# A change to a kernel

A Trainium2 kernel in raw Bass for eight cores. Each change is traced through the code before it is run; then its result is given, and at the end why.

## The inputs

From the reference program:

~~~python
kernel_name = 'mk_adj_ffn_d1_adj_r2_beff75'
_drawn_inputs = setup_inputs
def setup_inputs(seed: int=0):
    np.random.seed(seed)
    _w = jnp.asarray
    def _rec_inputs():
        import jax
        import jax.numpy as jnp
        _gk = jax.random.key(seed)
        x = -0.0002928 + 1 * jax.random.normal(jax.random.fold_in(_gk, 1), (4096, 256), jnp.float32)
        _a = jax.random.bernoulli(jax.random.fold_in(_gk, 2), 0.000488281, (4096, 4096))
        _a = jnp.logical_or(_a, jnp.swapaxes(_a, -1, -2))
        _a = jnp.logical_or(_a, jnp.eye(4096, dtype=bool))
        _af = _a.astype(jnp.float32)
        _af = _af * jax.random.uniform(jax.random.fold_in(_gk, 3), (4096, 4096), jnp.float32, 0.05, 5.41998)
        adj = _af
        return (x, adj)
    x, adj = _rec_inputs()
    def _L0_gnn_setup():
        import jax, jax.numpy as jnp
        import numpy as np
        N = 4096
        D = 256
        EPS = 1e-12
        key = jax.random.key(seed)
        k1, k2 = jax.random.split(key)
        cur = jax.random.normal(k1, (N, D), dtype=jnp.float32)
        incidence_m = jax.random.normal(k2, (N, N), dtype=jnp.float32)
        return {'cur': cur, 'incidence_m': incidence_m}
    _L0_gnn_all = _L0_gnn_setup()
    _L0_gnn_in = {k: v for k, v in _L0_gnn_all.items() if k in ()}
    del _L0_gnn_all
    def _L0_ffn_setup():
        import jax, jax.numpy as jnp
        import numpy as np
        MAX_THRESHOLD = 0.25
        B, S, D, E = (8, 2048, 256, 8)
        key = jax.random.key(seed)
        ks = jax.random.split(key, 5)
        scale = 1.0 / np.sqrt(D)
        return {'inputs': jax.random.normal(ks[0], (B, S, D), dtype=jnp.float32), 'W_gate': jax.random.normal(ks[1], (D, E), dtype=jnp.float32) * scale, 'b_gate': jnp.zeros((E,), dtype=jnp.float32), 'W_thr': jax.random.normal(ks[2], (D, 1), dtype=jnp.float32) * scale, 'b_thr': jnp.zeros((1,), dtype=jnp.float32), 'W_exp': jax.random.normal(ks[3], (E, D, D), dtype=jnp.float32) * scale, 'b_exp': jnp.zeros((E, D), dtype=jnp.float32)}
    _L0_ffn_all = _L0_ffn_setup()
    _L0_ffn_in = {k: v for k, v in _L0_ffn_all.items() if k in ('W_gate', 'b_gate', 'W_thr', 'b_thr', 'W_exp', 'b_exp')}
    del _L0_ffn_all
    return {'x': x, 'adj': adj, 'L0_ffn_W_gate': _L0_ffn_in['W_gate'], 'L0_ffn_b_gate': _L0_ffn_in['b_gate'], 'L0_ffn_W_thr': _L0_ffn_in['W_thr'], 'L0_ffn_b_thr': _L0_ffn_in['b_thr'], 'L0_ffn_W_exp': _L0_ffn_in['W_exp'], 'L0_ffn_b_exp': _L0_ffn_in['b_exp']}
def setup_inputs(seed=0):
    import zlib
    import numpy as np
    out = dict(_drawn_inputs(seed))
    spreads = {'L0_ffn_b_gate': (0.0, 0.1), 'L0_ffn_b_exp': (0.0, 0.1)}
    factors = {}
    for name, (base, spread) in spreads.items():
        noise = np.random.default_rng([zlib.crc32(name.encode()), seed]).standard_normal(out[name].shape)
        drawn = base * np.exp(spread * noise) if base else spread * noise
        out[name] = jnp.asarray(drawn.astype(out[name].dtype))
    for name, factor in factors.items():
        out[name] = (out[name] * factor).astype(out[name].dtype)
    return out
~~~

## The kernel

This version passes the check below. Parts that the changes do not touch are left out, as marked.

~~~python
from contextlib import ExitStack
import numpy as np
import concourse.bass as bass
import concourse.mybir as mybir
from concourse.bass_utils import run_bass_kernel_spmd
F32 = mybir.dt.float32
F32R = mybir.dt.float32r
BF16 = mybir.dt.bfloat16
ALU = mybir.AluOpType
ACT = mybir.ActivationFunctionType
AX = mybir.AxisListType
P = 128
CORES = 8
N = 4096
D = 256
E = 8
LN_EPS = 1e-5
NORM_EPS = 1e-12
MAX_THRESHOLD = 0.25
ROWS = N // CORES
G = ROWS // P
J = N // P
DH = D // P
ONES = 2
DX = D + ONES
NG = E + 1
NGP = NG + 1
PAIR = 2
PAIRS = E // PAIR
W_QUARTERS = 4
B_LOW = 32
B_ROWS = B_LOW + PAIRS
ROW_PAIR = 2
STAT = 3
SHARED = 3
JOINED = SHARED
CHUNK = 2
CHUNKS = J // CHUNK
WIDTH = CHUNK * SHARED * P
TILE = 1024
TILE_BLOCKS = TILE // P
TILES = J // TILE_BLOCKS
SIZE = [WIDTH] * CHUNKS + [TILE] * TILES
STEPS = len(SIZE)
FIRST_UNIT = [sum(SIZE[:s]) // P for s in range(STEPS + 1)]
RING = 24
ADJ_RING = 4
X_RING = 8
def place(s):
    first = FIRST_UNIT[s] % RING * P
    assert first + SIZE[s] <= RING * P
    return slice(first, first + SIZE[s])
def steps_over(s):
    return min(n for n in range(s + 1) if FIRST_UNIT[n] >= FIRST_UNIT[s + 1] - RING)
BATCHES = (tuple(range(SHARED)), (JOINED,))
EXPERTS = [(g, q) for batch in BATCHES for q in range(PAIRS) for g in batch]
LAST = len(EXPERTS) - 1
TILE_LOAD_AT = (1, 3, 5, 7)
OTHERS_LOAD_AT = 6
OWN_LOAD_AT = 10
W_LOAD_AT = (13, 15)
SIGNS_AT = (2, 4, 6, 7)
COUNT_JOINED_AT = 7
BOUND_JOINED_AT = 9
INVERSE_JOINED_AT = 11
DIAG_AT = 10
SPREAD_AT = 9
SCALE_MASK_AT = (11, 11, 13, 14)
JOIN_AT = (12, 12, 14, 15)
GATE_HIGH_AT = 8
GATE_LOW_AT = 8
B_HIGH_AT = 9
B_LOW_AT = 12
WARM_UP = 24
TURN_AT = (24, 28)
def build_program():
    nc = bass.Bass("TRN2", target_bir_lowering=False)
    x_all = nc.dram_tensor("x_all", [P, J // ROW_PAIR, D * ROW_PAIR], F32, kind="ExternalInput").ap()
    x_own = nc.dram_tensor("x_own", [P, G, D], F32, kind="ExternalInput").ap()
    adj_shared = nc.dram_tensor("adj_shared", [P, CHUNKS, WIDTH], F32, kind="ExternalInput").ap()
    adj_joined = nc.dram_tensor("adj_joined", [P, TILES, TILE], F32, kind="ExternalInput").ap()
    w_exp = nc.dram_tensor("w_exp", [P, DH, E * D], F32, kind="ExternalInput").ap()
    b_exp = nc.dram_tensor("b_exp", [PAIRS, PAIR * D], F32, kind="ExternalInput").ap()
    gate = nc.dram_tensor("gate", [P, DH, NG], F32, kind="ExternalInput").ap()
    gate_b = nc.dram_tensor("gate_b", [1, NG], F32, kind="ExternalInput").ap()
    out = nc.dram_tensor("out", [P, G, D], F32, kind="ExternalOutput").ap()
    with ExitStack() as ctx:
        def sb(name, shape, dt=F32):
            return ctx.enter_context(nc.sbuf_tensor(name, shape, dt))
        def sem(name):
            return ctx.enter_context(nc.semaphore(name))
        x_in = sb("x_in", [P, X_RING, CHUNK * D])
        adj_in = sb("adj_in", [P, ADJ_RING, WIDTH])
        adj_tile = sb("adj_tile", [P, TILES, TILE])
        xn_hi = sb("xn_hi", [P, J, DX], F32R)
        xn_lo = sb("xn_lo", [P, J, D], F32R)
        adj_hi = sb("adj_hi", [P, RING * P], F32R)
        adj_lo = sb("adj_lo", [P, RING * P], F32R)
        mask = sb("mask", [P, RING * P], F32R)
        w_hi = sb("w_hi", [P, DH, E * D], F32R)
        w_lo = sb("w_lo", [P, DH, E * D], F32R)
        scratch = sb("scratch", [P, J * P], BF16)
        idle_in = scratch[:, 0:512]
        signs = scratch
        mask_scaled = scratch[:, :].bitcast(F32)
        work = sb("work", [P, SHARED, D])
        b_in = work[:, :, :].rearrange("p g d -> p (g d)")[:, 0:PAIR * D]
        rows = b_in.rearrange("p (q i) -> p q i", q=PAIRS)
# ... lines 109 to 117 left out
        minus_half = sb("minus_half", [P, J])
# ... lines 119 to 121 left out
        count = sb("count", [P, G])
        count_least = sb("count_least", [P, G])
        inv_norm = sb("inv_norm", [P, G])
        inv_diag = sb("inv_diag", [P, P])
        degree = sb("degree", [P, G])
        inv_degree = sb("inv_degree", [P, G])
        masked_scale = sb("masked_scale", [P, G])
# ... lines 129 to 147 left out
        bank = [ctx.enter_context(nc.psum_tensor(f"bank{k}", [P, 512], F32)) for k in range(8)]
        agg = [bank[0], bank[2], bank[4], bank[6]]
        agg_m = [bank[1], bank[3], bank[5]]
# ... lines 151 to 155 left out
        FFN_BANKS = (2, 4, 5, 0, 1, 3)
        LAST_BANK = 6
        x_landed = [sem(f"x_landed{k}") for k in range(CHUNKS)]
        adj_landed = [sem(f"adj_landed{s}") for s in range(STEPS)]
        w_landed = [sem(f"w_landed{q}") for q in range(W_QUARTERS)]
# ... lines 161 to 173 left out
        xn_lo_ready = sem("xn_lo_ready")
# ... lines 175 to 184 left out
        w_hi_ready = sem("w_hi_ready")
        w_lo_ready = sem("w_lo_ready")
# ... lines 187 to 194 left out
        bounded = sem("bounded")
        inverse_joined = sem("inverse_joined")
        inverse_ready = sem("inverse_ready")
        degree_ready = sem("degree_ready")
        inv_degree_ready = sem("inv_degree_ready")
        counted = sem("counted")
        masked_scale_ready = sem("masked_scale_ready")
# ... lines 202 to 223 left out
        CONSTS = 7
        DEV_STEPS = 4
        def blocks_of(k):
            return slice(k * CHUNK, (k + 1) * CHUNK)
        def arrived(s):
            return adj_in[:, s % ADJ_RING, :] if s < CHUNKS else adj_tile[:, s - CHUNKS, :]
        def x_landing(k):
            return x_in[:, k % X_RING, :]
        def x_chunk(k):
            return x_landing(k).rearrange("p (d t) -> p t d", t=ROW_PAIR)
        def groups_of(b):
            return slice(BATCHES[b][0], BATCHES[b][-1] + 1)
        def combined_by(n):
            return PAIR * (n + 1)
        def w_place(q):
            return x_in[:, 2 * q:2 * q + 2, :].rearrange("p k e -> p (k e)")
        def w_quarter(t, q):
            h, part = divmod(q, 2)
            return t[:, h, part * TILE:(part + 1) * TILE]
        block = ctx.enter_context(nc.Block())
        @block.sync
        def _(sp):
            def load_x(k):
                if k >= X_RING:
                    sp.wait_ge(xn_lo_ready, k - X_RING + 1)
                sp.dma_start(x_landing(k), x_all[:, k, :]).then_inc(x_landed[k], 16)
            def load_adj(k):
                if k >= ADJ_RING:
                    sp.wait_ge(adj_lo_ready, k - ADJ_RING + 1)
                    sp.wait_ge(mask_ready, k - ADJ_RING + 1)
                sp.dma_start(arrived(k), adj_shared[:, k, :]).then_inc(adj_landed[k], 16)
            def load_tile(i):
                sp.dma_start(arrived(CHUNKS + i), adj_joined[:, i, :]).then_inc(adj_landed[CHUNKS + i], 16)
            def load_w(q):
                sp.wait_ge(xn_lo_ready, CHUNKS - X_RING + 2 * q + 2)
                sp.dma_start(w_place(q), w_quarter(w_exp, q)).then_inc(w_landed[q], 16)
            load_x(0)
            for k in range(CHUNKS):
                if k + 1 < CHUNKS:
                    load_x(k + 1)
                load_adj(k)
                if k in TILE_LOAD_AT:
                    load_tile(TILE_LOAD_AT.index(k))
                if k in W_LOAD_AT:
                    load_w(W_LOAD_AT.index(k))
                if k == OTHERS_LOAD_AT:
                    sp.wait_ge(b_zeroed, 1)
                    for row in (0, B_LOW):
                        sp.dma_start(b_in[row:row + PAIRS, :], b_exp).then_inc(b_landed, 16)
                    sp.wait_ge(gate_zeroed, 1)
                    sp.dma_start(gate_raw[:, :, 0:NG], gate).then_inc(gate_landed, 16)
                    sp.dma_start(gate_bias[:, :], gate_b.to_broadcast([P, NG])).then_inc(gate_b_landed, 16)
                if k == OWN_LOAD_AT:
                    sp.dma_start(x1[:, :, :], x_own).then_inc(own_landed, 16)
            for q in range(len(W_LOAD_AT), W_QUARTERS):
                load_w(q)
            for g in range(G):
                sp.wait_ge(combined, combined_by(EXPERTS.index((g, PAIRS - 1))))
                sp.dma_start(out[:, g, :], x1[:, g, :]).then_inc(stored, 16)
            sp.wait_ge(stored, 16 * G)
        @block.gpsimd
        def _(pool):
            nc.gpsimd.memset(minus_half[:, :], -0.5).then_inc(const_step, 1)
            nc.gpsimd.memset(sign_bias[:, :], -2.0 ** -120).then_inc(const_step, 1)
            nc.gpsimd.memset(ones[:, :], 1.0).then_inc(const_step, 1)
            nc.gpsimd.memset(ones_16[:, :], 1.0).then_inc(const_step, 1)
            nc.gpsimd.memset(half_16[:, 0:ONES], 0.5).then_inc(const_step, 1)
            nc.gpsimd.memset(half_16[:, ONES:2 * ONES], N / 2 / P).then_inc(const_step, 1)
            nc.gpsimd.memset(xn_hi[:, :, D:DX].bitcast(F32), 1.0).then_inc(ones_ready, 1)
            nc.gpsimd.memset(ident[:, :], 0.0)
            nc.gpsimd.memset(gate_raw[:, :, :], 0.0).then_inc(gate_zeroed, 1)
            nc.gpsimd.memset(b_in, 0.0).then_inc(b_zeroed, 1)
            def deviations(k):
                b = blocks_of(k)
                done = DEV_STEPS * k
                pool.wait_ge(stats0_done, k + 1)
                nc.gpsimd.tensor_scalar(rstd0[:, b], stats0[:, b, 2], 1 / D, LN_EPS, ALU.mult, ALU.add).then_inc(dev0_step, 1)
                nc.gpsimd.tensor_scalar(shift0[:, b], stats0[:, b, 1], -1.0, 0.0, ALU.mult, ALU.add).then_inc(dev0_step, 1)
                pool.wait_ge(dev0_step, done + 2)
                nc.gpsimd.tensor_tensor(rstd0[:, b], rstd0[:, b], minus_half[:, b], ALU.pow).then_inc(dev0_step, 1)
                pool.wait_ge(dev0_step, done + 3)
                nc.gpsimd.tensor_tensor(shift0[:, b], shift0[:, b], rstd0[:, b], ALU.mult).then_inc(dev0_step, 1)
            def b_low():
                part = b_parts[B_LOW:B_ROWS, :]
                pool.wait_ge(b_hi_ready, 1)
                pool.wait_ge(dev0_step, DEV_STEPS * (B_LOW_AT + 1))
                nc.gpsimd.tensor_tensor(part, b_in[B_LOW:B_ROWS, :], part.bitcast(F32), ALU.subtract).then_inc(b_parts_ready, 1)
                pool.wait_ge(b_parts_ready, 1)
            def pick_rows():
                pool.wait_ge(b_parts_ready, 1)
                nc.gpsimd.memset(rows, 0.0).then_inc(rows_step, 1)
                for i, row in enumerate((0, B_LOW)):
                    pool.wait_ge(rows_step, i + 1)
                    nc.gpsimd.affine_select(out=rows, in_=rows, compare_op=ALU.not_equal, fill=1.0, base=-row,
                                            pattern=[[-1, PAIRS], [0, P]], channel_multiplier=1).then_inc(rows_step, 1)
            def inverse_norms(groups):
                return nc.gpsimd.tensor_tensor(inv_norm[:, groups], count_least[:, groups],
                                               minus_half[:, 0:groups.stop - groups.start], ALU.pow)
            def inverse_deviation(g):
                pool.wait_ge(var_ready, g + 1)
                nc.gpsimd.tensor_scalar(rstd[:, g:g + 1], mean_var[:, g, 1:2], LN_EPS, None, ALU.add).then_inc(eps_added, 1)
                pool.wait_ge(eps_added, g + 1)
                nc.gpsimd.tensor_tensor(rstd[:, g:g + 1], rstd[:, g:g + 1], minus_half[:, 0:1], ALU.pow).then_inc(rstd_ready, 1)
            for k in range(CHUNKS):
                deviations(k)
                if k == 4:
                    nc.gpsimd.affine_select(out=ident[:, :], in_=ident[:, :], compare_op=ALU.not_equal, fill=1.0, base=0,
                                            pattern=[[-1, P]], channel_multiplier=1).then_inc(const_step, 1)
                if k == INVERSE_JOINED_AT:
                    pool.wait_ge(bound_joined, 1)
                    inverse_norms(slice(JOINED, G)).then_inc(inverse_joined, 1)
                if k == B_LOW_AT:
                    b_low()
            pick_rows()
            pool.wait_ge(bounded, SHARED)
            inverse_norms(groups_of(0)).then_inc(inverse_ready, 1)
            for g in range(G):
                inverse_deviation(g)
        @block.scalar
        def _(act):
            def high(s):
                if s < CHUNKS:
                    act.wait_ge(adj_landed[s], 16)
                else:
                    act.wait_ge(joined, s - CHUNKS + 1)
                if steps_over(s):
                    act.wait_ge(step_done, steps_over(s))
                nc.scalar.activation(adj_hi[:, place(s)], arrived(s), ACT.Copy).then_inc(adj_hi_ready, 1)
            def normalise_x(k):
                act.wait_ge(dev0_step, DEV_STEPS * (k + 1))
                for t in range(CHUNK):
                    j = k * CHUNK + t
                    part = x_chunk(k)[:, t, :]
                    nc.scalar.activation(part, part, ACT.Identity, bias=shift0[:, j:j + 1], scale=rstd0[:, j:j + 1]
                                         ).then_inc(xn_ready, 1)
                act.wait_ge(xn_ready, (k + 1) * CHUNK)
                nc.scalar.activation(xn_hi[:, blocks_of(k), 0:D], x_chunk(k), ACT.Copy).then_inc(xn_hi_ready, 1)
            def signs_of(i):
                act.wait_ge(adj_landed[CHUNKS + i], 16)
                if i == 0:
                    act.wait_ge(step_done, 1)
                nc.scalar.activation(signs[:, i * TILE:(i + 1) * TILE], arrived(CHUNKS + i), ACT.Sign,
                                     bias=sign_bias[:, 0:1], scale=2.0 ** 100).then_inc(signs_ready, 1)
            def gate_high():
                act.wait_ge(gate_landed, 16)
                nc.scalar.activation(gate_hi, gate_raw[:, :, :], ACT.Copy).then_inc(gate_hi_ready, 1)
            def b_high():
                act.wait_ge(b_landed, 32)
                nc.scalar.activation(b_parts[:, :], b_in, ACT.Copy).then_inc(b_hi_ready, 1)
            def pair_rows():
                act.wait_ge(rows_step, 3)
                nc.scalar.activation(b_rows[:, :, :], rows, ACT.Copy).then_inc(b_rows_ready, 1)
            def w_high(q):
                act.wait_ge(w_landed[q], 16)
                nc.scalar.activation(w_quarter(w_hi, q), w_place(q), ACT.Copy).then_inc(w_hi_ready, 1)
            def turn_high(g):
                act.wait_ge(x2_turned, g + 1)
                nc.scalar.activation(x2_hi[:, g, :], turned[g], ACT.Copy).then_inc(x2_hi_ready, 1)
            def exponents(b):
                act.wait_ge(top_ready, b + 1)
                for g in BATCHES[b]:
                    nc.scalar.activation(expd[:, g, 0:E], logits[:, g, 0:E], ACT.Exp, bias=minus_top[:, g:g + 1],
                                         accum_out=total[:, g:g + 1])
                nc.scalar.activation(expd[:, groups_of(b), E:NG], logits[:, groups_of(b), E:NG], ACT.Tanh, scale=-0.5
                                     ).then_inc(exp_ready, 1)
            def choose(b):
                act.wait_ge(bias_ready, b + 1)
                for g in BATCHES[b]:
                    nc.scalar.activation(weight[:, g, :], expd[:, g, 0:E], ACT.Relu, bias=thr_bias[:, g:g + 1],
                                         scale=2 / MAX_THRESHOLD, accum_out=wsum[:, 0, g:g + 1]).then_inc(chosen, 1)
            act.wait_ge(const_step, 2)
            nc.scalar.activation(table_out[:, :], sign_bias[:, :], ACT.Exp)
            high(0)
            for k in range(CHUNKS):
                normalise_x(k)
                if k + 1 < CHUNKS:
                    high(k + 1)
                if k in SIGNS_AT:
                    signs_of(SIGNS_AT.index(k))
                if k == GATE_HIGH_AT:
                    gate_high()
                if k == B_HIGH_AT:
                    b_high()
            w_high(0)
            w_high(1)
            high(CHUNKS)
            pair_rows()
            w_high(2)
            high(CHUNKS + 1)
            w_high(3)
            high(CHUNKS + 2)
            high(CHUNKS + 3)
            for g in BATCHES[0]:
                turn_high(g)
            exponents(0)
            choose(0)
            turn_high(JOINED)
            exponents(1)
            choose(1)
        @block.vector
        def _(dve):
            def statistics_x(k):
                dve.wait_ge(x_landed[k], 16)
                pair = stats0[:, blocks_of(k), :].rearrange("p t i -> p (t i)")
                nc.vector.bn_stats(pair, x_landing(k)).then_inc(stats0_done, 1)
            def low_x(k):
                dve.wait_ge(xn_hi_ready, k + 1)
                nc.vector.tensor_tensor(xn_lo[:, blocks_of(k), :], x_chunk(k), xn_hi[:, blocks_of(k), 0:D].bitcast(F32),
                                        ALU.subtract).then_inc(xn_lo_ready, 1)
            def masks(k):
                dve.wait_ge(adj_landed[k], 16)
                if steps_over(k):
                    dve.wait_ge(step_done, steps_over(k))
                nc.vector.tensor_scalar(mask[:, place(k)], arrived(k), 0.0, None, ALU.is_gt).then_inc(mask_ready, 1)
            def low(s):
                dve.wait_ge(adj_hi_ready, s + 1)
                if steps_over(s):
                    dve.wait_ge(step_done, steps_over(s))
                nc.vector.tensor_tensor(adj_lo[:, place(s)], arrived(s), adj_hi[:, place(s)].bitcast(F32), ALU.subtract
                                        ).then_inc(adj_lo_ready, 1)
            def bound_joined_count():
                dve.wait_ge(sign_sum_ready, 1)
                nc.vector.tensor_scalar(count_least[:, JOINED:G], sign_sum[:, 0:1], NORM_EPS ** 2, None, ALU.max
                                        ).then_inc(bound_joined, 1)
            def diagonal():
                dve.wait_ge(const_step, CONSTS)
                dve.wait_ge(inverse_joined, 1)
                nc.vector.tensor_scalar(inv_diag[:, :], ident[:, :], inv_norm[:, JOINED:G], None, ALU.mult
                                        ).then_inc(diag_ready, 1)
            def blocks(t):
                return t.rearrange("p (b r) -> p b r", r=P)
            def scaled(i):
                return mask_scaled[:, i % 2 * TILE:(i % 2 + 1) * TILE]
            def scale_mask(i):
                dve.wait_ge(spread_ready, 1)
                if i >= 2:
                    dve.wait_ge(joined, i - 1)
                along = inv_spread.unsqueeze(1).to_broadcast([P, TILE_BLOCKS, P])
                nc.vector.scalar_tensor_tensor(blocks(scaled(i)), blocks(arrived(CHUNKS + i)), 0.0, along, ALU.is_gt, ALU.mult
                                               ).then_inc(mask_scaled_ready, 1)
            def join(i):
                dve.wait_ge(mask_scaled_ready, i + 1)
                nc.vector.tensor_tensor(arrived(CHUNKS + i), arrived(CHUNKS + i), scaled(i), ALU.add).then_inc(joined, 1)
            def w_low(q):
                dve.wait_ge(w_hi_ready, q + 1)
                nc.vector.tensor_tensor(w_quarter(w_lo, q), w_place(q), w_quarter(w_hi, q).bitcast(F32), ALU.subtract
                                        ).then_inc(w_lo_ready, 1)
            def gate_low():
                dve.wait_ge(gate_hi_ready, 1)
                nc.vector.tensor_tensor(gate_lo, gate_raw[:, :, :], gate_hi.bitcast(F32), ALU.subtract
                                        ).then_inc(gate_lo_ready, 1)
            def bound_counts():
                dve.wait_ge(step_done, CHUNKS)
                for g in BATCHES[0]:
                    nc.vector.tensor_scalar(count_least[:, g:g + 1], agg_m[g][:, D:D + 1], NORM_EPS ** 2, None, ALU.max
                                            ).then_inc(bounded, 1)
            def counts():
                for g in BATCHES[0]:
                    nc.vector.tensor_copy(count[:, g:g + 1], agg_m[g][:, D:D + 1]).then_inc(counted, 1)
            def degrees():
                dve.wait_ge(counted, SHARED)
                dve.wait_ge(inverse_ready, 1)
                for g in BATCHES[0]:
                    nc.vector.scalar_tensor_tensor(degree[:, g:g + 1], count[:, g:g + 1], inv_norm[:, g:g + 1],
                                                   agg[g][:, D:D + 1], ALU.mult, ALU.add).then_inc(degree_ready, 1)
            def inverse_degrees():
                dve.wait_ge(degree_ready, SHARED)
                groups = groups_of(0)
                nc.vector.reciprocal(inv_degree[:, groups], degree[:, groups]).then_inc(inv_degree_ready, 1)
                dve.wait_ge(inv_degree_ready, 1)
                nc.vector.tensor_tensor(masked_scale[:, groups], inv_degree[:, groups], inv_norm[:, groups], ALU.mult
                                        ).then_inc(masked_scale_ready, 1)
            def inverse_degree_joined():
                dve.wait_ge(step_done, STEPS)
                nc.vector.reciprocal(inv_degree[:, JOINED:G], agg[JOINED][:, D:D + 1]).then_inc(inv_degree_ready, 1)
            def add_first(g):
                if g == 0:
                    dve.wait_ge(own_landed, 16)
                nc.vector.scalar_tensor_tensor(x1[:, g, :], agg[g][:, 0:D], inv_degree[:, g:g + 1], x1[:, g, :],
                                               ALU.mult, ALU.add).then_inc(added_first, 1)
            def add_masked(g):
                dve.wait_ge(masked_scale_ready, 1)
                dve.wait_ge(added_first, g + 1)
                nc.vector.scalar_tensor_tensor(x1[:, g, :], agg_m[g][:, 0:D], masked_scale[:, g:g + 1], x1[:, g, :],
                                               ALU.mult, ALU.add).then_inc(added, 1)
            def add_joined():
                dve.wait_ge(inv_degree_ready, 2)
                nc.vector.scalar_tensor_tensor(x1[:, JOINED, :], agg[JOINED][:, 0:D], inv_degree[:, JOINED:G],
                                               x1[:, JOINED, :], ALU.mult, ALU.add).then_inc(added, 1)
            def statistics(g):
                dve.wait_ge(added, g + 1)
                nc.vector.bn_stats(stats[:, g, :], x1[:, g, :]).then_inc(stats_ready, 1)
            def variance(g):
                dve.wait_ge(stats_ready, g + 1)
                nc.vector.bn_aggr(mean_var[:, g, :], stats[:, g, :]).then_inc(var_ready, 1)
            def normalise(g):
                dve.wait_ge(rstd_ready, g + 1)
                if g == 0:
                    dve.wait_ge(b_rows_ready, 1)
                if g == JOINED:
                    dve.wait_ge(x2_turned, 1)
                nc.vector.tensor_scalar(work[:, g % SHARED, :], x1[:, g, :], mean_var[:, g, 0:1], rstd[:, g:g + 1],
                                        ALU.subtract, ALU.mult).then_inc(xn2_ready, 1)
            def turn_low(g):
                dve.wait_ge(x2_hi_ready, g + 1)
                nc.vector.tensor_tensor(x2_lo[:, g, :], turned[g], x2_hi[:, g, :].bitcast(F32), ALU.subtract
                                        ).then_inc(x2_lo_ready, 1)
            def top(b):
                groups, n = groups_of(b), len(BATCHES[b])
                if b == 0:
                    dve.wait_ge(gate_b_landed, 16)
# ... lines 535 to 545 left out
            def thresholds(b):
                groups = groups_of(b)
                dve.wait_ge(exp_ready, b + 1)
                nc.vector.scalar_tensor_tensor(thr_bias[:, groups], expd[:, groups, E], 1.0, total[:, groups],
                                               ALU.subtract, ALU.mult).then_inc(bias_ready, 1)
            def weights(b):
                groups = groups_of(b)
                dve.wait_ge(chosen, groups.stop)
                nc.vector.scalar_tensor_tensor(wsum[:, 1, groups], wsum[:, 0, groups], 0.0, wsum[:, 0, groups],
                                               ALU.is_equal, ALU.add).then_inc(guarded, 1)
                dve.wait_ge(guarded, b + 1)
                nc.vector.reciprocal(wsum[:, 2, groups], wsum[:, 1, groups]).then_inc(inv_wsum_ready, 1)
                dve.wait_ge(inv_wsum_ready, b + 1)
                for g in BATCHES[b]:
                    nc.vector.tensor_scalar(weight_n[:, g, :], weight[:, g, :], wsum[:, 2, g:g + 1], None, ALU.mult
                                            ).then_inc(weights_ready, 1)
            def combine(n):
                g, q = EXPERTS[n]
                dve.wait_ge(weights_ready, g + 1)
                for i in range(PAIR):
                    e = q * PAIR + i
                    products = bank[FFN_BANKS[n % len(FFN_BANKS)]][:, i * D:(i + 1) * D]
                    if n == LAST:
                        products = bank[LAST_BANK if i else FFN_BANKS[n % len(FFN_BANKS)]][:, 0:D]
                        dve.wait_ge(experts_ready, n + i + 1)
                    elif i == 0:
# ... lines 572 to 574 left out
                    elif (g, q - 1) in EXPERTS:
                        dve.wait_ge(combined, combined_by(EXPERTS.index((g, q - 1))))
                    nc.vector.scalar_tensor_tensor(x1[:, g, :], products, weight_n[:, g, e:e + 1], x1[:, g, :],
                                                   ALU.mult, ALU.add).then_inc(combined, 1)
            nc.vector.memset(idle_in, 0.0).then_inc(idle_zeroed, 1)
            statistics_x(0)
            statistics_x(1)
            for k in range(CHUNKS):
                masks(k)
                low(k)
                if k + 2 < CHUNKS:
                    statistics_x(k + 2)
                low_x(k)
                if k == BOUND_JOINED_AT:
                    bound_joined_count()
                if k == DIAG_AT:
                    diagonal()
                for i in range(TILES):
                    if k == SCALE_MASK_AT[i]:
                        scale_mask(i)
                for i in range(TILES):
                    if k == JOIN_AT[i]:
                        join(i)
                if k == GATE_LOW_AT:
                    gate_low()
            w_low(0)
            w_low(1)
            low(CHUNKS)
            w_low(2)
            low(CHUNKS + 1)
            bound_counts()
            counts()
            w_low(3)
            low(CHUNKS + 2)
            degrees()
            inverse_degrees()
            add_first(0)
            add_first(1)
            add_masked(0)
            add_first(2)
            statistics(0)
            add_masked(1)
            variance(0)
            low(CHUNKS + 3)
            statistics(1)
            add_masked(2)
            variance(1)
            statistics(2)
            normalise(0)
            variance(2)
            normalise(1)
            turn_low(0)
            normalise(2)
            turn_low(1)
            turn_low(2)
            inverse_degree_joined()
            add_joined()
            statistics(JOINED)
            variance(JOINED)
            top(0)
            normalise(JOINED)
            thresholds(0)
            weights(0)
            combine(0)
            turn_low(JOINED)
            for n in range(1, 4):
                combine(n)
# ... lines 642 to 645 left out
            weights(1)
            for n in range(6, len(EXPERTS)):
                combine(n)
        @block.tensor
        def _(pe):
            def multiply_tile(s, j, at, g):
                a_hi, a_lo, m = (t[:, place(s).start + at:place(s).start + at + P] for t in (adj_hi, adj_lo, mask))
                x_hi, x_lo = xn_hi[:, j, :], xn_lo[:, j, :]
                start, stop = j == 0, j == J - 1
                nc.tensor.matmul(agg[g][:, 0:DX], a_hi, x_hi, start=start, stop=False)
                nc.tensor.matmul(agg[g][:, 0:D], a_hi, x_lo, start=False, stop=False)
                mm = nc.tensor.matmul(agg[g][:, 0:DX], a_lo, x_hi, start=False, stop=stop)
                if g != JOINED:
                    nc.tensor.matmul(agg_m[g][:, 0:DX], m, x_hi, start=start, stop=False)
                    mm = nc.tensor.matmul(agg_m[g][:, 0:D], m, x_lo, start=False, stop=stop)
                if at + P == SIZE[s]:
                    mm.then_inc(step_done, 1)
            def count_signs():
                pe.wait_ge(signs_ready, TILES)
                nc.tensor.matmul(sign_sum, ones_16[:, :], half_16[:, ONES:2 * ONES], start=True, stop=False)
                for j in range(J):
                    mm = nc.tensor.matmul(sign_sum, signs[:, j * P:(j + 1) * P], half_16[:, 0:ONES],
                                          start=False, stop=(j == J - 1))
                mm.then_inc(sign_sum_ready, 1)
            def spread():
                pe.wait_ge(bound_joined, 1)
                pe.wait_ge(diag_ready, 1)
                nc.tensor.matmul(inv_spread, ones[:, :], inv_diag[:, :], start=True, stop=True).then_inc(spread_ready, 1)
            def turn(g):
                pe.wait_ge(xn2_ready, g + 1)
                if g == 0:
                    pe.wait_ge(joined, TILES)
                elif g == 1:
                    pe.wait_ge(added, 1)
                elif g == JOINED:
                    pe.wait_ge(x2_lo_ready, 1)
                for h in range(DH):
                    mm = nc.tensor.transpose(turned[g][:, h * P:(h + 1) * P], work[:, g % SHARED, h * P:(h + 1) * P], ident[:, :])
                mm.then_inc(x2_turned, 1)
            def gates(b):
                if b == 0:
                    pe.wait_ge(gate_lo_ready, 1)
                    pe.wait_ge(added, 2)
                pe.wait_ge(x2_lo_ready, groups_of(b).stop)
                for k, g in enumerate(BATCHES[b]):
                    at = k * 2 * NGP
# ... lines 692 to 697 left out
            def multiply(o, g, at):
                q, first = divmod(at.start, PAIR * D)
                nc.tensor.matmul(o, b_rows[:, q, :], b_parts[:, first:first + at.stop - at.start], start=True, stop=False)
                parts = [(a, w, h) for h in range(DH) for a, w in ((x2_lo, w_hi), (x2_hi, w_lo), (x2_hi, w_hi))]
                for i, (a, w, h) in enumerate(parts):
                    mm = nc.tensor.matmul(o, a[:, g, h * P:(h + 1) * P], w[:, h, at], start=False, stop=(i == len(parts) - 1))
                return mm
            def experts(n):
                g, q = EXPERTS[n]
                if n == 0:
                    pe.wait_ge(b_rows_ready, 1)
                    pe.wait_ge(b_parts_ready, 1)
                    pe.wait_ge(w_lo_ready, W_QUARTERS)
                    pe.wait_ge(added, SHARED)
                pe.wait_ge(x2_lo_ready, g + 1)
                ring = len(FFN_BANKS)
# ... lines 714 to 722 left out
                if n < LAST:
                    multiply(o[:, :], g, slice(q * PAIR * D, (q + 1) * PAIR * D)).then_inc(experts_ready, 1)
                    return
                e = q * PAIR
                multiply(o[:, 0:D], g, slice(e * D, (e + 1) * D)).then_inc(experts_ready, 1)
                pe.wait_ge(added, G)
                multiply(bank[LAST_BANK][:, 0:D], g, slice((e + 1) * D, (e + 2) * D)).then_inc(experts_ready, 1)
            pe.wait_ge(idle_zeroed, 1)
            for _ in range(WARM_UP):
                nc.tensor.matmul(idle_out, idle_in[:, 0:P], idle_in, start=True, stop=True)
            pe.wait_ge(ones_ready, 1)
            for k in range(CHUNKS):
                pe.wait_ge(mask_ready, k + 1)
                pe.wait_ge(adj_lo_ready, k + 1)
                pe.wait_ge(xn_lo_ready, k + 1)
                for t in range(CHUNK):
                    for g in range(SHARED):
# ... lines 740 to 767 left out
    w_exp = np.asarray(L0_ffn_W_exp)
# ... lines 769 to 790 left out
~~~

## The check

Each version is built for the chip and then run in the instruction-level simulator with its race detector on. The run must end, and the outputs must be finite and agree with the reference within bounds. A version can fail by a data race, a semaphore race, a deadlock, NaN or inf, wrong values, a read of memory that it has not written, or a refusal by the build. The simulator fills memory that was never written with NaN and refuses most reads of bytes that still belong to an earlier tile.

## Change 1, to the kernel above

~~~diff
--- before.py
+++ after.py
@@ -45,7 +45,7 @@
 FIRST_UNIT = [sum(SIZE[:s]) // P for s in range(STEPS + 1)]
 RING = 24
 ADJ_RING = 4
-X_RING = 8
+X_RING = 6
 def place(s):
     first = FIRST_UNIT[s] % RING * P
     assert first + SIZE[s] <= RING * P
@@ -55,23 +55,25 @@
 BATCHES = (tuple(range(SHARED)), (JOINED,))
 EXPERTS = [(g, q) for batch in BATCHES for q in range(PAIRS) for g in batch]
 LAST = len(EXPERTS) - 1
-TILE_LOAD_AT = (1, 3, 5, 7)
-OTHERS_LOAD_AT = 6
-OWN_LOAD_AT = 10
-W_LOAD_AT = (13, 15)
-SIGNS_AT = (2, 4, 6, 7)
+TILE_LOAD_AT = (3, 4, 5, 6)
+W_LOAD_AT = (2, 6, 10, 13)
+OTHERS_LOAD_AT = 7
+OWN_LOAD_AT = 12
+SIGNS_AT = (3, 5, 6, 7)
+W_HIGH_AT = (3, 7, 11, 14)
+W_LOW_AT = (3, 7, 11, 14)
 COUNT_JOINED_AT = 7
 BOUND_JOINED_AT = 9
 INVERSE_JOINED_AT = 11
 DIAG_AT = 10
 SPREAD_AT = 9
-SCALE_MASK_AT = (11, 11, 13, 14)
-JOIN_AT = (12, 12, 14, 15)
+SCALE_MASK_AT = (11, 11, 12, 13)
+JOIN_AT = (12, 12, 13, 14)
 GATE_HIGH_AT = 8
 GATE_LOW_AT = 8
 B_HIGH_AT = 9
 B_LOW_AT = 12
-WARM_UP = 24
+WARM_UP = 36
 TURN_AT = (24, 28)
 def build_program():
     nc = bass.Bass("TRN2", target_bir_lowering=False)
@@ -90,6 +92,7 @@
         def sem(name):
             return ctx.enter_context(nc.semaphore(name))
         x_in = sb("x_in", [P, X_RING, CHUNK * D])
+        w_in = sb("w_in", [P, TILE])
         adj_in = sb("adj_in", [P, ADJ_RING, WIDTH])
         adj_tile = sb("adj_tile", [P, TILES, TILE])
         xn_hi = sb("xn_hi", [P, J, DX], F32R)
@@ -235,8 +238,6 @@
             return slice(BATCHES[b][0], BATCHES[b][-1] + 1)
         def combined_by(n):
             return PAIR * (n + 1)
-        def w_place(q):
-            return x_in[:, 2 * q:2 * q + 2, :].rearrange("p k e -> p (k e)")
         def w_quarter(t, q):
             h, part = divmod(q, 2)
             return t[:, h, part * TILE:(part + 1) * TILE]
@@ -255,17 +256,16 @@
             def load_tile(i):
                 sp.dma_start(arrived(CHUNKS + i), adj_joined[:, i, :]).then_inc(adj_landed[CHUNKS + i], 16)
             def load_w(q):
-                sp.wait_ge(xn_lo_ready, CHUNKS - X_RING + 2 * q + 2)
-                sp.dma_start(w_place(q), w_quarter(w_exp, q)).then_inc(w_landed[q], 16)
-            load_x(0)
+                if q > 0:
+                    sp.wait_ge(w_lo_ready, q)
+                sp.dma_start(w_in[:, :], w_quarter(w_exp, q)).then_inc(w_landed[q], 16)
             for k in range(CHUNKS):
-                if k + 1 < CHUNKS:
-                    load_x(k + 1)
+                load_x(k)
                 load_adj(k)
+                if k in W_LOAD_AT:
+                    load_w(W_LOAD_AT.index(k))
                 if k in TILE_LOAD_AT:
                     load_tile(TILE_LOAD_AT.index(k))
-                if k in W_LOAD_AT:
-                    load_w(W_LOAD_AT.index(k))
                 if k == OTHERS_LOAD_AT:
                     sp.wait_ge(b_zeroed, 1)
                     for row in (0, B_LOW):
@@ -275,8 +275,6 @@
                     sp.dma_start(gate_bias[:, :], gate_b.to_broadcast([P, NG])).then_inc(gate_b_landed, 16)
                 if k == OWN_LOAD_AT:
                     sp.dma_start(x1[:, :, :], x_own).then_inc(own_landed, 16)
-            for q in range(len(W_LOAD_AT), W_QUARTERS):
-                load_w(q)
             for g in range(G):
                 sp.wait_ge(combined, combined_by(EXPERTS.index((g, PAIRS - 1))))
                 sp.dma_start(out[:, g, :], x1[:, g, :]).then_inc(stored, 16)
@@ -316,9 +314,8 @@
                     pool.wait_ge(rows_step, i + 1)
                     nc.gpsimd.affine_select(out=rows, in_=rows, compare_op=ALU.not_equal, fill=1.0, base=-row,
                                             pattern=[[-1, PAIRS], [0, P]], channel_multiplier=1).then_inc(rows_step, 1)
-            def inverse_norms(groups):
-                return nc.gpsimd.tensor_tensor(inv_norm[:, groups], count_least[:, groups],
-                                               minus_half[:, 0:groups.stop - groups.start], ALU.pow)
+            def inverse_norm(g):
+                return nc.gpsimd.tensor_tensor(inv_norm[:, g:g + 1], count_least[:, g:g + 1], minus_half[:, 0:1], ALU.pow)
             def inverse_deviation(g):
                 pool.wait_ge(var_ready, g + 1)
                 nc.gpsimd.tensor_scalar(rstd[:, g:g + 1], mean_var[:, g, 1:2], LN_EPS, None, ALU.add).then_inc(eps_added, 1)
@@ -331,12 +328,13 @@
                                             pattern=[[-1, P]], channel_multiplier=1).then_inc(const_step, 1)
                 if k == INVERSE_JOINED_AT:
                     pool.wait_ge(bound_joined, 1)
-                    inverse_norms(slice(JOINED, G)).then_inc(inverse_joined, 1)
+                    inverse_norm(JOINED).then_inc(inverse_joined, 1)
                 if k == B_LOW_AT:
                     b_low()
             pick_rows()
-            pool.wait_ge(bounded, SHARED)
-            inverse_norms(groups_of(0)).then_inc(inverse_ready, 1)
+            for g in BATCHES[0]:
+                pool.wait_ge(bounded, g + 1)
+                inverse_norm(g).then_inc(inverse_ready, 1)
             for g in range(G):
                 inverse_deviation(g)
         @block.scalar
@@ -375,7 +373,10 @@
                 nc.scalar.activation(b_rows[:, :, :], rows, ACT.Copy).then_inc(b_rows_ready, 1)
             def w_high(q):
                 act.wait_ge(w_landed[q], 16)
-                nc.scalar.activation(w_quarter(w_hi, q), w_place(q), ACT.Copy).then_inc(w_hi_ready, 1)
+                nc.scalar.activation(w_quarter(w_hi, q), w_in[:, :], ACT.Copy).then_inc(w_hi_ready, 1)
+            def count_of(g):
+                act.wait_ge(bounded, SHARED)
+                nc.scalar.activation(count[:, g:g + 1], agg_m[g][:, D:D + 1], ACT.Copy).then_inc(counted, 1)
             def turn_high(g):
                 act.wait_ge(x2_turned, g + 1)
                 nc.scalar.activation(x2_hi[:, g, :], turned[g], ACT.Copy).then_inc(x2_hi_ready, 1)
@@ -393,24 +394,22 @@
                                          scale=2 / MAX_THRESHOLD, accum_out=wsum[:, 0, g:g + 1]).then_inc(chosen, 1)
             act.wait_ge(const_step, 2)
             nc.scalar.activation(table_out[:, :], sign_bias[:, :], ACT.Exp)
-            high(0)
             for k in range(CHUNKS):
                 normalise_x(k)
-                if k + 1 < CHUNKS:
-                    high(k + 1)
+                high(k)
+                if k in W_HIGH_AT:
+                    w_high(W_HIGH_AT.index(k))
                 if k in SIGNS_AT:
                     signs_of(SIGNS_AT.index(k))
                 if k == GATE_HIGH_AT:
                     gate_high()
                 if k == B_HIGH_AT:
                     b_high()
-            w_high(0)
-            w_high(1)
             high(CHUNKS)
             pair_rows()
-            w_high(2)
             high(CHUNKS + 1)
-            w_high(3)
+            for g in BATCHES[0]:
+                count_of(g)
             high(CHUNKS + 2)
             high(CHUNKS + 3)
             for g in BATCHES[0]:
@@ -466,7 +465,7 @@
                 nc.vector.tensor_tensor(arrived(CHUNKS + i), arrived(CHUNKS + i), scaled(i), ALU.add).then_inc(joined, 1)
             def w_low(q):
                 dve.wait_ge(w_hi_ready, q + 1)
-                nc.vector.tensor_tensor(w_quarter(w_lo, q), w_place(q), w_quarter(w_hi, q).bitcast(F32), ALU.subtract
+                nc.vector.tensor_tensor(w_quarter(w_lo, q), w_in[:, :], w_quarter(w_hi, q).bitcast(F32), ALU.subtract
                                         ).then_inc(w_lo_ready, 1)
             def gate_low():
                 dve.wait_ge(gate_hi_ready, 1)
@@ -477,21 +476,17 @@
                 for g in BATCHES[0]:
                     nc.vector.tensor_scalar(count_least[:, g:g + 1], agg_m[g][:, D:D + 1], NORM_EPS ** 2, None, ALU.max
                                             ).then_inc(bounded, 1)
-            def counts():
-                for g in BATCHES[0]:
-                    nc.vector.tensor_copy(count[:, g:g + 1], agg_m[g][:, D:D + 1]).then_inc(counted, 1)
-            def degrees():
+            def degree_of(g):
                 dve.wait_ge(counted, SHARED)
-                dve.wait_ge(inverse_ready, 1)
-                for g in BATCHES[0]:
-                    nc.vector.scalar_tensor_tensor(degree[:, g:g + 1], count[:, g:g + 1], inv_norm[:, g:g + 1],
-                                                   agg[g][:, D:D + 1], ALU.mult, ALU.add).then_inc(degree_ready, 1)
-            def inverse_degrees():
-                dve.wait_ge(degree_ready, SHARED)
-                groups = groups_of(0)
-                nc.vector.reciprocal(inv_degree[:, groups], degree[:, groups]).then_inc(inv_degree_ready, 1)
-                dve.wait_ge(inv_degree_ready, 1)
-                nc.vector.tensor_tensor(masked_scale[:, groups], inv_degree[:, groups], inv_norm[:, groups], ALU.mult
+                dve.wait_ge(inverse_ready, g + 1)
+                nc.vector.scalar_tensor_tensor(degree[:, g:g + 1], count[:, g:g + 1], inv_norm[:, g:g + 1],
+                                               agg[g][:, D:D + 1], ALU.mult, ALU.add).then_inc(degree_ready, 1)
+            def inverse_degree(g):
+                dve.wait_ge(degree_ready, g + 1)
+                nc.vector.reciprocal(inv_degree[:, g:g + 1], degree[:, g:g + 1]).then_inc(inv_degree_ready, 1)
+            def scale_of_masked(g):
+                dve.wait_ge(inv_degree_ready, g + 1)
+                nc.vector.tensor_tensor(masked_scale[:, g:g + 1], inv_degree[:, g:g + 1], inv_norm[:, g:g + 1], ALU.mult
                                         ).then_inc(masked_scale_ready, 1)
             def inverse_degree_joined():
                 dve.wait_ge(step_done, STEPS)
@@ -499,15 +494,16 @@
             def add_first(g):
                 if g == 0:
                     dve.wait_ge(own_landed, 16)
+                dve.wait_ge(inv_degree_ready, g + 1)
                 nc.vector.scalar_tensor_tensor(x1[:, g, :], agg[g][:, 0:D], inv_degree[:, g:g + 1], x1[:, g, :],
                                                ALU.mult, ALU.add).then_inc(added_first, 1)
             def add_masked(g):
-                dve.wait_ge(masked_scale_ready, 1)
+                dve.wait_ge(masked_scale_ready, g + 1)
                 dve.wait_ge(added_first, g + 1)
                 nc.vector.scalar_tensor_tensor(x1[:, g, :], agg_m[g][:, 0:D], masked_scale[:, g:g + 1], x1[:, g, :],
                                                ALU.mult, ALU.add).then_inc(added, 1)
             def add_joined():
-                dve.wait_ge(inv_degree_ready, 2)
+                dve.wait_ge(inv_degree_ready, G)
                 nc.vector.scalar_tensor_tensor(x1[:, JOINED, :], agg[JOINED][:, 0:D], inv_degree[:, JOINED:G],
                                                x1[:, JOINED, :], ALU.mult, ALU.add).then_inc(added, 1)
             def statistics(g):
@@ -581,48 +577,52 @@
             statistics_x(1)
             for k in range(CHUNKS):
                 masks(k)
-                low(k)
                 if k + 2 < CHUNKS:
                     statistics_x(k + 2)
                 low_x(k)
+                low(k)
+                if k in W_LOW_AT:
+                    w_low(W_LOW_AT.index(k))
                 if k == BOUND_JOINED_AT:
                     bound_joined_count()
                 if k == DIAG_AT:
                     diagonal()
                 for i in range(TILES):
+                    if k == JOIN_AT[i]:
+                        join(i)
+                for i in range(TILES):
                     if k == SCALE_MASK_AT[i]:
                         scale_mask(i)
-                for i in range(TILES):
-                    if k == JOIN_AT[i]:
-                        join(i)
                 if k == GATE_LOW_AT:
                     gate_low()
-            w_low(0)
-            w_low(1)
             low(CHUNKS)
-            w_low(2)
             low(CHUNKS + 1)
             bound_counts()
-            counts()
-            w_low(3)
+            degree_of(0)
+            inverse_degree(0)
+            scale_of_masked(0)
+            add_first(0)
+            degree_of(1)
+            add_masked(0)
+            inverse_degree(1)
+            statistics(0)
+            scale_of_masked(1)
+            variance(0)
             low(CHUNKS + 2)
-            degrees()
-            inverse_degrees()
-            add_first(0)
             add_first(1)
-            add_masked(0)
+            degree_of(2)
+            add_masked(1)
+            inverse_degree(2)
+            statistics(1)
+            scale_of_masked(2)
+            variance(1)
+            normalise(0)
+            low(CHUNKS + 3)
             add_first(2)
-            statistics(0)
-            add_masked(1)
-            variance(0)
-            low(CHUNKS + 3)
-            statistics(1)
+            normalise(1)
             add_masked(2)
-            variance(1)
             statistics(2)
-            normalise(0)
             variance(2)
-            normalise(1)
             turn_low(0)
             normalise(2)
             turn_low(1)
~~~

### Trace

1. The hunks in order.
 - Constants: X_RING 8 to 6, new load, W_HIGH_AT/W_LOW_AT, scale and join places, WARM_UP 36.
 - New SBUF `w_in` [P, 1024]; `w_place` gone.
 - SP: `load_w` waits on `w_lo_ready`, `load_x(k)` sits at trip k, the tail `load_w` loop is gone.
 - Pool: `inverse_norm(g)` per group, with `inverse_ready` now reaching 3.
 - ACT: `w_high` reads `w_in`; new `count_of` reads agg_m (banks 1, 3, 5) and increments `counted`; `high(k)` follows `normalise_x(k)`; `w_high` moves inside the loop.
 - DVE: `w_low` reads `w_in`; `counts` is gone; degree work is per group; `add_joined` waits for G; loop and tail are reordered.

2. Space and shapes. x_in falls from 8·512·4 = 16384 to 12288 bytes a partition and w_in adds 1024·4 = 4096, so the total is unchanged. `w_quarter(w_exp, q)` is [P, 1024] for every q, which matches `w_in[:, :]`, the w_hi quarter and the w_lo quarter.

3. Could the single w_in be overwritten early? `load_w(1)` waits `w_lo_ready >= 1`. `w_low(0)` waits `w_hi_ready >= 1`, so by then both the ACT read and the DVE read of quarter 0 are complete. q=2 and q=3 repeat this with 2 and 3. Each quarter has its own `w_landed[q]`, so no two DMAs fill one count.

4. x_in with six slots. `load_x(6)` writes slot 0 after `xn_lo_ready >= 1`. `low_x(0)` is the last reader: it waits `xn_hi_ready >= 1`, and the ACT copy follows `xn_ready`, the Pool deviations and `stats0_done`. At k=15, slot 3 waits for 10, i.e. `low_x(9)`, its previous holder. No reader is left over.

5. Can SP block on a consumer that needs a later load?
 - `load_x(k)` needs low_x(k-6), and `load_adj(k)` needs low(k-4). Before low(k-4), DVE runs statistics_x(k-2), whose load is already issued.
 - SP trip 6: `load_w(1)` needs w_low(0) at DVE trip 3. That trip runs statistics_x(5), low_x(3), low(3), and needs ACT's w_high(0). Quarter 0 was issued at SP trip 2, x chunk 5 at trip 5.
 - SP trip 10: `load_w(2)` needs w_low(1) at DVE trip 7. It needs x chunk 9 (issued) and quarter 1 (issued at trip 6).
 - SP trip 13: `load_w(3)` needs w_low(2) at DVE trip 11, which needs statistics_x(13). `load_x(13)` precedes `load_w(3)` in that trip. The margin is thin, but the order holds.
 - Trips 14 and 15 follow; w_low(3) sits at DVE trip 14 with its load issued at 13.

6. ACT trips. Trip 3 is normalise_x(3), high(3), w_high(0), signs_of(0). Tile 0 is issued at SP trip 3; tiles 1, 2 and 3 at trips 4, 5 and 6, for ACT trips 5, 6 and 7. In SP trip 6 the tile follows `load_w(1)`, whose wait needs only ACT trip 3 up to w_high(0). signs_of(0) still waits `step_done >= 1`, behind all 36 warm-up matmuls that read scratch.

7. Ring waits. high(4) has steps_over = 1 and high(11) has 8; PE step 7 needs only DVE trip 7. high(16) waits 14, high(17) 15, high(18) 16 and high(19) 17. Each asks for a step whose inputs precede it on both engines.

8. Does joining before scaling block or clobber? Trip 11: scale 0, 1. Trip 12: join 0, 1, then scale 2 with `joined >= 1`. Trip 13: join 2, then scale 3 with `joined >= 2`. Trip 14: join 3. Slot 0 is rewritten after join 0, slot 1 after join 1. Each join finds `mask_scaled_ready >= i+1` satisfiable. high(16..19) come after the loop and wait on `joined`.

9. The chain before scale 0: bound_joined at DVE 9, then Pool trip 11, whose deviations(11) need statistics_x(11) from DVE trip 9. diagonal at DVE 10 follows, and then the spread. The spread call and its exact place are in omitted kernel lines; SPREAD_AT and COUNT_JOINED_AT are unchanged, and DVE trips 9 to 11 ask PE for no more than `step_done` 8.

10. New PSUM reads by ACT: could `count_of` meet DVE or PE in banks 1, 3, 5? It waits `bounded >= SHARED`, so the three DVE reads are complete, and those followed `step_done >= 16`. The next DVE instruction is `degree_of(0)` behind `counted >= 3`. PE then writes bank 6 for the joined tiles. The Trainium skill's PSUM page makes even read against read in one bank × quadrant a collision; the two waits keep these reads apart. An ACT read of fp32 PSUM into SBUF is legal.

11. Does that placement deadlock? count_of comes after high(17). DVE's low(17) needs high(17), then bound_counts follows. low(18) needs high(18), which is behind count_of, and count_of needs only bound_counts. PE reaches step 15 without them.

12. Per-group chain, with increments checked. Pool waits bounded g+1 and raises inverse_ready 1, 2, 3. degree_of(g) waits inverse_ready g+1; inverse_degree(g) waits degree_ready g+1; scale_of_masked(g) and add_first(g) wait inv_degree_ready g+1; add_masked(g) waits masked_scale_ready g+1 and added_first g+1. The DVE calls run in group order 0, 1, 2 for each, and every producer is issued before its consumer. inverse_degree_joined brings inv_degree_ready to 4, exactly the new `G`. Every semaphore has one incrementing engine, so no foreign increment can meet a wait.

13. Tail order. normalise(0) needs rstd_ready 1; Pool gets there after three inverse_norms and var_ready 1, neither needing low(19). If PE turns group 0 near j = 24 as TURN_AT suggests (the call is omitted), that needs xn2_ready 1 and joined 4, both reachable without step 20. turn(1) needs xn2_ready 2; normalise(1) follows low(19), which needs step_done 17. No cycle appears.

14. Turned banks are defined in omitted lines. Has a guard weakened? Old `added >= 1` implied that add_first(1) had been issued; now it does not. However, turn(1) also waits xn2_ready 2, whose chain through rstd, variance and statistics proves added 2. turn(2) needs normalise(2), hence added 3. For turn(0), the wait on joined 4 points to the spread bank. normalise(2) still follows turn_low(0), as before.

15. work and rows: normalise(0) still waits b_rows_ready before writing work, and normalise(1) follows on DVE. b_in loads at SP 7, ahead of b_high at ACT 9 and gate_high at ACT 8. x1 loads at SP 12 and add_first(0) waits own_landed.

16. Removed names `w_place`, `counts`, `degrees`, `inverse_degrees` and `inverse_norms` have no printed caller left. Combine, experts, gates and top are partly omitted and unchanged; experts still wait w_lo_ready 4 and added 3.

17. Weighing: no fault surfaced. The riskiest new access is ACT's `count_of` read of banks 1, 3, 5, closed by `act.wait_ge(bounded, SHARED)` before it and `dve.wait_ge(counted, SHARED)` after. Next is SP's stall in `load_w(3)`, closed by `load_x(13)` coming before it. The forecast is a pass, with the remaining doubt in the omitted bank assignments.

Verdict before the run: it passes the check (chance of passing: 88 in 100).

### Result

The version passed the check. It also gave the right result on a Trainium2 chip.

## Why change 1 passed

A near version deadlocked:

~~~text
DeadlockException: Deadlock detected!
simulate(): machine quiescent with 5 timeline(s) still parked — deadlock:
  Core 0: DVE waits for SP, SP waits for DVE.
  Core 0: DVE is stuck at I-605 (EventSemaphore, just before kernel.py:427): x_landed12 (Sem112) is 0 and must be >= 16. SP I-110 (DMACopy, kernel.py:250) would add 16, but comes 3 instructions after I-107, where SP is stuck.
  Core 0: SP is stuck at I-107 (EventSemaphore, just before kernel.py:261): w_lo_ready (Sem165) is 2 and must be >= 3. DVE I-613 (TensorTensor, kernel.py:468) would add 1, but comes 8 instructions after I-605, where DVE is stuck; 1 more instruction would add to it.
[cut]
~~~

From that version to this one:

~~~diff
--- before.py
+++ after.py
@@ -57,10 +57,10 @@
 LAST = len(EXPERTS) - 1
 TILE_LOAD_AT = (3, 4, 5, 6)
-W_LOAD_AT = (2, 5, 9, 11)
+W_LOAD_AT = (2, 6, 10, 13)
 OTHERS_LOAD_AT = 7
 OWN_LOAD_AT = 12
 SIGNS_AT = (3, 5, 6, 7)
-W_HIGH_AT = (3, 6, 10, 12)
-W_LOW_AT = (3, 6, 10, 13)
+W_HIGH_AT = (3, 7, 11, 14)
+W_LOW_AT = (3, 7, 11, 14)
 COUNT_JOINED_AT = 7
 BOUND_JOINED_AT = 9
@@ -589,9 +589,9 @@
                     diagonal()
                 for i in range(TILES):
+                    if k == JOIN_AT[i]:
+                        join(i)
+                for i in range(TILES):
                     if k == SCALE_MASK_AT[i]:
                         scale_mask(i)
-                for i in range(TILES):
-                    if k == JOIN_AT[i]:
-                        join(i)
                 if k == GATE_LOW_AT:
                     gate_low()
~~~

The tightest place is SP trip 13. `load_w(3)` stops SP until `w_lo_ready` is 3, which `w_low(2)` supplies at DVE trip 11, behind `statistics_x(13)`. That needs chunk 13, and `load_x(k)` stands before `load_w` in the same trip. The code's rule: for q > 0 and `W_LOW_AT[q-1] + 2 < CHUNKS`, `W_LOAD_AT[q]` must be at least `W_LOW_AT[q-1] + 2`. Here 6 ≥ 5, 10 ≥ 9, 13 ≥ 13.

The near version had 11 against 10 + 2 = 12. SP stopped at trip 11 with `w_lo_ready` 2; DVE trip 10 waited for `x_landed12` before `w_low(2)`, and `load_x(12)` lay behind SP's wait. The message names exactly this pair (I-107 and I-605). `W_LOAD_AT = (2, 6, 10, 13)` with `W_LOW_AT = (3, 7, 11, 14)` removes it.

The near version had a second cycle behind that one, not run: its DVE trip 12 issued `scale_mask(2)`, which waits `joined` ≥ 1, before `join(0)` on the same engine. The join loop now comes first, so `joined` can reach 2 before `scale_mask(2)`, and `scale_mask(3)` at trip 13 needs only 2.

The trace in hindsight. The forecast was right. Step 5 decided it: `load_w(3)` needs chunk 13, issued earlier in that trip; the near run shows this cycle when the load comes too soon. Step 8 closed the join order.

Step 9 is false in "ask PE for no more than `step_done` 8": `bound_joined_count` at trip 9 also waits `sign_sum_ready`, and `scale_mask` at trip 11 waits `spread_ready`, both from PE. Their issue places are left out; the completed run settles that doubt for the simulator.

Step 17 ranked `count_of` above the SP stall, though the stall has no trip to spare. Steps 13 and 14 rested on left-out turn and bank lines, which the check did not fault.

To carry over. When a load that waits on a consumer is moved within one in-order DMA-issuing stream, check that every input the consumer's engine awaits before the releasing instruction is issued ahead of that wait. Check likewise that same-engine waits follow their increments when loop bodies are reordered.
